# Four-layer graph network: neighbour aggregation, edge messages, gated update, layer norms

A Trainium2 kernel in raw Bass, and a series of changes to it. Each change is traced through the code, then its result is given.

The 50000 node rows are handled as NG = 131 groups of 384, and each phase (plain, normalised, edge, gate) walks its groups through `each_group`: an unrolled head, a `Fori` loop of four groups per turn, and an unrolled tail. SP loads and stores rows, Pool gathers messages by index, PE transposes, aggregates and convolves into PSUM, ScalarE evacuates PSUM and applies functions, and VectorE does elementwise work and statistics. SBUF buffers rotate over `SLOTS = 4` slots, or over two turns. Order comes from counting semaphores: `Group.wait` for group g asks for base + g + 1, with base starting at `CREDIT`. In the gate phase a group is finished over several later steps, with an inner norm at lag 1 and an outer norm at a longer lag that `both_norms` takes from `GATE_LAGS`; inside the loop `exists` is always true.

## The inputs

The reference program's inputs, by name, type and shape:

~~~text
x: float32 [50000, 128]
src: int32 [25000]
dst: int32 [25000]
edge_attr_64: float32 [25000, 64]
L0_gnn_W1_l: float32 [128, 128]
L0_gnn_W1_r: float32 [128, 128]
L0_gnn_b1: float32 [128]
L0_gnn_W2_l: float32 [128, 128]
L0_gnn_W2_r: float32 [128, 128]
L0_gnn_b2: float32 [128]
L1_gnn_W_neigh1: float32 [128, 128]
L1_gnn_b_neigh1: float32 [128]
L1_gnn_W_self1: float32 [128, 128]
L1_gnn_b_self1: float32 [128]
L1_gnn_W_neigh2: float32 [128, 128]
L1_gnn_b_neigh2: float32 [128]
L1_gnn_W_self2: float32 [128, 128]
L1_gnn_b_self2: float32 [128]
L2_gnn_W1_l: float32 [128, 128]
L2_gnn_W1_r: float32 [128, 128]
L2_gnn_b1: float32 [128]
L2_gnn_W2_l: float32 [128, 128]
L2_gnn_W2_r: float32 [128, 128]
L2_gnn_b2: float32 [128]
L3_gnn_W1: float32 [320, 128]
L3_gnn_b1: float32 [128]
L3_gnn_W2: float32 [128, 128]
L3_gnn_b2: float32 [128]
L3_gnn_Wg: float32 [256, 128]
L3_gnn_bg: float32 [128]
L3_gnn_Wt: float32 [256, 128]
L3_gnn_bt: float32 [128]
L3_gnn_gamma: float32 [128]
L3_gnn_beta: float32 [128]
~~~

## The kernel

This version passes the check below. Parts that the changes do not touch are left out, as marked.

~~~python
from contextlib import ExitStack
import concourse.bass as bass
from concourse import mybir
F32 = mybir.dt.float32
BF16 = mybir.dt.bfloat16
I32 = mybir.dt.int32
ALU = mybir.AluOpType
ACT = mybir.ActivationFunctionType
AX_X = mybir.AxisListType.X
P = 128
N, D, E, DE = 50000, 128, 25000, 64
TILES = 3
GN = TILES * P
NG = -(-N // GN)
NP = NG * GN
WIN = GN // 2
HALF = WIN // TILES
NW = 2 * NG
WT = -(-NW // P)
ROW = -(-E // P)
EP = ROW * P
EPAD = EP + 2 * P
CH = 4
NEG = EP // P // CH
OUTSIDE = 1 << 20
SLOTS = 4
LEAD = 3
GATE_LAGS = (0, 1, 2, 4, 5)
LN_EPS, NORM_EPS = 1e-5, 1e-12
CREDIT = 4
WEIGHTS = ["L0_gnn_W1_l", "L0_gnn_W1_r", "L0_gnn_W2_l", "L0_gnn_W2_r",
           "L1_gnn_W_neigh1", "L1_gnn_W_self1", "L1_gnn_W_neigh2", "L1_gnn_W_self2",
           "L2_gnn_W1_l", "L2_gnn_W1_r", "L2_gnn_W2_l", "L2_gnn_W2_r",
           "W1_src", "W1_dst", "W1_edge", "L3_gnn_W2", "Wg_self", "Wt_self", "Wg_agg", "Wt_agg"]
BIASES = ["L0_gnn_b1", "L0_gnn_b2", "L1_gnn_b_neigh1", "L1_gnn_b_neigh2", "L2_gnn_b1", "L2_gnn_b2",
          "L3_gnn_b2", "L3_gnn_bg", "L3_gnn_bt",
          "L1_gnn_b_self1", "L1_gnn_b_self2", "L3_gnn_gamma", "L3_gnn_beta"]
NB = 9
class Count:
    def __init__(self, sem, unit=1, start=0):
        self.sem, self.unit, self.base = sem, unit, start
class Group:
    def __init__(self, eng, it, c, kept):
        self.eng, self.it, self.c, self.kept = eng, it, c, kept
    def __add__(self, k):
        return Group(self.eng, self.it, self.c + k, self.kept)
    def __sub__(self, k):
        return self + -k
    @property
    def slot(self):
        return self.c % SLOTS
    @property
    def turn(self):
        return self.c % 2
    @property
    def number(self):
        return self.c if self.it is None else self.it * SLOTS + self.c
    def exists(self, n=NG):
        return self.it is not None or 0 <= self.c < n
    def value(self, unit, const):
        if self.it is None:
            return const
        if (unit, const) not in self.kept:
            self.kept[unit, const] = self.eng.snap(self.it * unit + const)
        return self.kept[unit, const]
    def wait(self, count, ago=0):
        const = count.base + count.unit * (self.c + 1 - ago)
        self.eng.wait_ge(count.sem, self.value(SLOTS * count.unit, const))
    def wait_slot(self, counts, ago=0):
        count = counts[self.slot]
        const = count.base + count.unit * (self.c // SLOTS + 1 - ago)
        self.eng.wait_ge(count.sem, self.value(count.unit, const))
def each_group(eng, n, ahead, step, behind=0):
    from_loop, loops = -(-behind // SLOTS), (n - ahead) // SLOTS
    for c in range(SLOTS * from_loop):
        step(Group(eng, None, c, {}))
    with eng.Fori(from_loop, loops) as it:
        kept = {}
        for c in range(SLOTS):
            step(Group(eng, it, c, kept))
    for c in range(SLOTS * loops, n + behind):
        step(Group(eng, None, c, {}))
def first(eng, c):
    return Group(eng, None, c, {})
def gnn_kernel(nc, x, src_flat, dst_flat, dst_before, dst_after, edge_cols, edge_attr, weights,
               biases, b1_col, out):
    ctx = ExitStack()
    with ctx:
        def sb(name, shape, dt=F32):
            return ctx.enter_context(nc.sbuf_tensor(name, shape, dt))
        def sem(name):
            return ctx.enter_context(nc.semaphore(name))
        def count(name, start=CREDIT):
            return Count(sem(name), 1, start)
        def ring(name, unit, start=0):
            return [Count(sem(f"{name}{s}"), unit, start) for s in range(SLOTS)]
        h1, x1, h2, x2, h3, x3 = [nc.dram_tensor(n, (NP, D), F32, kind="Internal").ap()
                                  for n in ("h1", "x1", "h2", "x2", "h3", "x3")]
        message_rows = nc.dram_tensor("message_rows", (EPAD, D), F32, kind="Internal").ap()
        inv_flat = nc.dram_tensor("inv_flat", (EPAD, 1), F32, kind="Internal").ap()
# ... lines 101 to 155 left out
        pair = [ctx.enter_context(nc.psum_tensor(f"banks{2 * i}", [P, 1024], F32)) for i in range(4)]
        bank = [pair[i // 2][:, 512 * (i % 2):512 * (i % 2) + 512] for i in range(8)]
        def w(name):
            k = WEIGHTS.index(name)
            return w_sb[:, k * P:(k + 1) * P]
        def b(name):
            k = BIASES.index(name)
            return b_sb[:, k * P:(k + 1) * P]
        def tiles(ap):
            return ap.rearrange("p (t f) -> p t f", t=TILES)
# ... lines 166 to 231 left out
        PHASES = [
# ... lines 233 to 241 left out
        NODE = [idx_set, own_turned, own_kept, agg_made, spread_set, out_made]
        UNIT = [agg_kept_a, sq_done, root_done, cap_done, rinv_done]
        NORM = [sum_res, stats_done, mv_done]
        STEPS = {
# ... lines 246 to 252 left out
        ACT_COUNTS = [idx_set, own_kept, agg_kept_a, sq_done, root_done, std_done, relu_done, hidden_done,
                      gates_done, done_a]
        DVE_COUNTS = [spread_set, agg_kept_v, cap_done, rinv_done, sum_res, shift_done,
                      stats_done, mv_done, rstd_done, done_v, diff_done, gated_done, upd_done,
                      inner_stats, inner_mean, mean_done, variances_set, gamma_done]
        PE_COUNTS = [own_turned, agg_made, out_made, messages_made]
        POOL_COUNTS = [beta_done, powers_done]
# ... lines 260 to 276 left out
        def both_norms(g):
            inner, outer = ((g - lag).exists() for lag in GATE_LAGS[1::2])
            return slice(0 if inner else 1, 2 if outer else 1) if inner or outer else None
        def of_group(table, g):
            rows = table.shape[0] // GN * GN
            return table[0:rows, :].rearrange("(g p t) f -> p g (t f)", p=P, t=TILES)[
                :, bass.ds(g.number, 1), :].rearrange("p g f -> p (g f)")
# ... lines 284 to 307 left out
        class Extra:
# ... lines 309 to 332 left out
            def wait(self, *counted):
                eng = self.eng
                item = eng.snap(self.item, min_val=1, max_val=1 << 20)
                values = [eng.snap(item * unit) for _, unit in counted]
                for (one, _), value in zip(counted, values):
                    eng.wait_ge(one, value)
                eng.sem_inc(self.passed, 1)
        dst_i = sb("dst_i", [P, ROW], I32)
# ... lines 341 to 384 left out
        LOADS = [(dst_i[:, :], dst_flat[0:EP, :].rearrange("(p k) o -> p (k o)", p=P)),
# ... lines 386 to 389 left out
        def _(sp):
# ... lines 391 to 401 left out
            for c in out_left:
                sp.sem_inc(c.sem, 16)
            tails = [0]
            def load_pieces(pieces, into):
# ... lines 406 to 410 left out
            def load(g, table, tile, into):
                if table is x and g.it is None and g.c == NG - 1:
                    load_pieces(last_pieces(x, tile), into)
                else:
                    sp.dma_start(tile, of_group(table, g)).then_inc(into.sem, 16)
            def stores_landed(n):
                for s, c in enumerate(out_left):
                    sp.wait_ge(c.sem, c.base + c.unit * len(range(s, n, SLOTS)))
                sp.sem_inc(phase_done, 1)
            def node_phase(phase):
                last_reads = [diff_done, beta_done] if phase["kind"] == "gate" else [own_turned]
                result, late = {"relu": (relu_done, 1), "unit": (done_v, 2), "unit_ln": (done_v, 4),
                                "ln": (done_a, 4), "gate": (done_a, 6)}[phase["kind"]]
                def loads(g):
                    for last_read in last_reads:
                        g.wait(last_read, ago=SLOTS)
                    load(g, phase["own"], own[:, g.slot, :], own_in[g.slot])
                    if phase["res"] is not None:
                        g.wait(sum_res, ago=SLOTS)
                        load(g, phase["res"], res[:, g.slot, :], res_in[g.slot])
                def step(g):
                    if (g + LEAD).exists():
                        loads(g + LEAD)
                    if (g - late).exists():
                        store(g - late)
                def store(g):
                    g.wait(result)
                    if phase["out"] is out and g.it is None and g.c == NG - 1:
                        (tile, rows), (tile_rest, rows_rest) = last_pieces(out, done[:, g.slot, :])
                        sp.dma_start(rows, tile).then_inc(tail_out, 16)
                        sp.dma_start(rows_rest, tile_rest).then_inc(out_left[g.slot].sem, 16)
                        sp.wait_ge(tail_out, 16)
                    else:
                        sp.dma_start(of_group(phase["out"], g), done[:, g.slot, :]) \
                            .then_inc(out_left[g.slot].sem, 16)
                for c in range(LEAD):
                    loads(first(sp, c))
                each_group(sp, NG, LEAD + 1, step, behind=late)
                stores_landed(NG)
            def edge_phase():
                def loads(g):
                    g.wait(own_turned, ago=SLOTS)
                    into = own_in[g.slot]
                    if g.it is None and g.c == NEG - 1:
                        at = g.c * CH * P
                        whole, rest = divmod(E - at, P)
                        split = at + whole * P
                        load_pieces(((e_attr[:, g.slot, 0:whole, :],
                                      edge_attr[at:split, :].rearrange("(c p) f -> p c f", p=P)),
                                     (e_attr[0:rest, g.slot, whole, :], edge_attr[split:E, :])), into)
                    else:
                        sp.dma_start(e_attr[:, g.slot, :, :], of_chunks(edge_attr, g)).then_inc(into.sem, 16)
                def step(g):
                    if (g + LEAD).exists(NEG):
                        loads(g + LEAD)
                    g.wait(done_v)
                    sp.dma_start(of_chunks(message_rows, g), e_out[:, g.slot, :, :]) \
                        .then_inc(out_left[g.slot].sem, 16)
                for c in range(LEAD):
                    loads(first(sp, c))
                each_group(sp, NEG, LEAD + 1, step)
                stores_landed(NEG)
            walk(sp, lambda phase: edge_phase() if phase["kind"] == "edge" else node_phase(phase))
        @block.gpsimd
        def _(pool):
# ... lines 476 to 481 left out
            pool.iota(base_i[:, :], pattern=[[WIN, NW]], base=0, channel_multiplier=0)
            pool.iota(part_i[:, :], pattern=[[1, 1]], base=0, channel_multiplier=1).then_inc(shaped, 1)
            pool.memset(ident[:, :], 0.0).then_inc(shaped, 1)
            pool.memset(ones_row[:, :], 1.0)
# ... lines 486 to 493 left out
            pool.affine_select(out=ident[:, :], in_=ident[:, :], compare_op=ALU.not_equal, fill=1.0,
                               base=0, pattern=[[-1, P]], channel_multiplier=1).then_inc(shaped, 1)
            def fetch(into, table, at, bound, counted):
                pool.indirect_dma_start(into, None, table, bass.IndirectOffsetOnAxis(ap=at, axis=0),
                                        bounds_check=bound, oob_is_err=False) \
                    .then_inc(counted, 16)
# ... lines 500 to 510 left out
            def node_phase(phase, extra_rounds):
                table = message_rows if phase["kind"] == "gate" else phase["own"]
                bound = (E if phase["kind"] == "gate" else N) - 1
                def gather(g):
                    g.wait(idx_set)
                    g.wait(agg_made, ago=SLOTS)
                    pool.sem_inc(gathers_begun, 1)
                    for k in range(2):
                        fetch(msg[:, g.slot, k, :], table, idx[:, g.slot, k:k + 1], bound, msg_in[g.slot].sem)
                def more(g):
                    for k in range(2):
                        extra.rounds(g, k, lambda r, window: fetch_round(r, window))
                def fetch_round(r, window):
                    start = pool.value_load(start_row[:, bass.ds(window, 1)], min_val=0, max_val=EP)
                    at = nc.s_assert_within(start + r * P + P, 0, EPAD - P)
                    extra.wait((more_used, 1))
                    pool.dma_start(x_dst[:, :], dst_flat[bass.ds(at, P), :]).then_inc(more_at, 16)
                    pool.dma_start(x_inv[:, :], inv_flat[bass.ds(at, P), :]).then_inc(more_at, 16)
                    if phase["kind"] == "gate":
                        pool.dma_start(x_msg[:, :], message_rows[bass.ds(at, P), :]).then_inc(more_at, 16)
                        extra.wait((more_at, 48))
                        pool.dma_start(x_src[:, :], src_flat[bass.ds(at, P), :]).then_inc(more_in, 16)
                    else:
                        pool.dma_start(x_src[:, :], src_flat[bass.ds(at, P), :]).then_inc(more_at, 16)
                        extra.wait((more_at, 48))
                        fetch(x_msg[:, :], table, x_src[:, :], N - 1, more_in)
                def add_beta(g):
                    g.wait_slot(own_in)
                    g.wait(sum_res, ago=SLOTS)
                    beta = b("L3_gnn_beta").rearrange("p (o f) -> p o f", o=1).to_broadcast([P, TILES, P])
                    pool.tensor_tensor(tiles(hb[:, g.slot, :]), tiles(own[:, g.slot, :]), beta, ALU.add) \
                        .then_inc(beta_done.sem, 1)
                def raise_variances(g):
                    which = both_norms(g)
                    if which is None:
                        return
                    g.wait(variances_set)
                    pool.tensor_tensor(powers[:, g.slot, which, :], variances[:, g.slot, which, :],
                                       minus_half[:, which, :], ALU.pow).then_inc(powers_done.sem, 1)
                def step(g):
                    if (g + LEAD).exists():
                        gather(g + LEAD)
                    if extra_rounds and (g + 1).exists():
                        more(g + 1)
                    if phase["kind"] == "gate":
                        if (g + 1).exists():
                            add_beta(g + 1)
                        raise_variances(g)
                if phase["kind"] == "gate":
                    add_beta(first(pool, 0))
                    pool.sem_inc(powers_done.sem, 1)
                for c in range(LEAD):
                    gather(first(pool, c))
                if extra_rounds:
                    more(first(pool, 0))
                each_group(pool, NG, LEAD, step, behind=GATE_LAGS[-1] if phase["kind"] == "gate" else 0)
            def edge_phase():
                def gathers(g):
                    g.wait(idx_set)
                    g.wait(own_turned, ago=SLOTS)
                    pool.sem_inc(gathers_begun, 1)
                    for c in range(CH):
                        for k, rows in enumerate((hs, hd)):
                            at = k * CH + c
                            fetch(rows[:, g.slot, c, :], x3, idx[:, g.slot, at:at + 1], N - 1,
                                  hs_in[g.slot].sem)
                each_group(pool, NEG, 0, gathers)
            walk(pool, lambda phase: edge_phase() if phase["kind"] == "edge" else
                 extra.choose(lambda extra_rounds: node_phase(phase, extra_rounds)))
        @block.scalar
        def _(act):
            for c in ACT_COUNTS:
                act.sem_inc(c.sem, CREDIT)
            act.wait_ge(tables_ready, 1)
            act.activation(root[:, 0, :], eps_ln[:, :].to_broadcast([P, TILES]), ACT.Sqrt).then_inc(table_in, 1)
            act.wait_ge(table_in, 1)
            def node_phase(phase):
                kind = phase["kind"]
                table = t_pos if kind == "gate" else t_src
                def stage(g):
                    act.activation(idx[:, g.slot, 0:2], table[:, bass.ds(g.number * 2, 2)], ACT.Copy) \
                        .then_inc(idx_set.sem, 1)
                def keep(g):
                    g.wait(own_turned)
                    g.wait(out_made, ago=2)
                    act.activation(own_t[:, g.turn, :], bank[g.turn][:, 0:GN], ACT.Copy).then_inc(own_kept.sem, 1)
                    if kind != "relu":
                        g.wait(agg_made)
                        act.activation(agg_t[:, g.turn, :], bank[2 + g.turn][:, 0:GN], ACT.Copy) \
                            .then_inc(agg_kept_a.sem, 1)
                def relu(g):
                    g.wait(out_made)
                    g.wait_slot(out_left, ago=1)
                    act.activation(done[:, g.slot, :], bank[4 + g.turn][:, 0:GN], ACT.Relu) \
                        .then_inc(relu_done.sem, 1)
                def norms(g):
                    made = bank[4 + g.turn][:, 0:GN]
                    g.wait(out_made)
                    g.wait(done_v if kind == "unit" else sum_res, ago=SLOTS)
                    act.activation(positive[:, g.slot, :], made, ACT.Relu)
                    for t in range(TILES):
                        squared = act.activation(squares[:, g.turn, t * P:(t + 1) * P], made[:, t * P:(t + 1) * P], ACT.Square,
                                                 accum_out=sumsq[:, g.slot, t:t + 1])
                    squared.then_inc(sq_done.sem, 1)
                    g.wait(sq_done)
                    act.activation(root[:, g.slot, :], sumsq[:, g.slot, :], ACT.Sqrt).then_inc(root_done.sem, 1)
                def deviation(g):
                    g.wait(mv_done)
                    act.activation(root_ln[:, g.slot, :], mv[:, g.slot, :, 1], ACT.Sqrt, bias=eps_ln[:, :]) \
                        .then_inc(std_done.sem, 1)
                def gates(g):
                    g.wait(out_made)
                    g.wait(upd_done, ago=2)
                    made = pair[2 + g.turn][:, 0:TILES * 2 * P].rearrange("p (t k f) -> p t k f", t=TILES, k=2)
                    act.activation(tiles(gate[:, g.turn, :]), made[:, :, 0, :], ACT.Sigmoid)
                    act.activation(tiles(trans[:, g.turn, :]), made[:, :, 1, :], ACT.Tanh) \
                        .then_inc(gates_done.sem, 1)
                def sum_squares(g):
                    g.wait(mean_done)
                    for t in range(TILES):
                        tile = slice(t * P, (t + 1) * P)
                        squared = act.activation(squares[:, g.turn, tile], y_all[:, g.slot, tile], ACT.Square,
                                                 bias=less_mean[:, g.slot, t:t + 1],
                                                 accum_out=sumsq[:, g.slot, t:t + 1])
                    squared.then_inc(sq_done.sem, 1)
                def normalise(g):
                    g.wait(shift_done)
                    g.wait_slot(out_left, ago=1)
                    scale = powers[:, (g + 4).slot, 1, :] if kind == "gate" else rstd[:, g.slot, :]
                    for t in range(TILES):
                        tile = slice(t * P, (t + 1) * P)
                        last = act.activation(done[:, g.slot, tile], y_all[:, g.slot, tile], ACT.Identity,
                                              scale=scale[:, t:t + 1], bias=shift[:, g.slot, t:t + 1])
                    last.then_inc(done_a.sem, 1)
                def step(g):
                    if (g + 1).exists():
                        keep(g + 1)
                    if (g + SLOTS).exists():
                        g.wait(agg_made)
                        stage(g + SLOTS)
                    late = {"ln": 1, "unit_ln": 2}.get(kind)
                    if late and (g - late).exists():
                        deviation(g - late)
                    if g.exists() and kind != "ln":
                        {"relu": relu, "unit": norms, "unit_ln": norms, "gate": gates}[kind](g)
                    if kind == "gate" and (g - 3).exists():
                        sum_squares(g - 3)
                    result = {"ln": 2, "gate": 5}.get(kind)
                    if result and (g - result).exists():
                        normalise(g - result)
                for c in range(SLOTS):
                    stage(first(act, c))
                keep(first(act, 0))
                each_group(act, NG, SLOTS, step, behind={"ln": 2, "unit_ln": 3, "gate": 5}.get(kind, 0))
            def edge_phase():
                def stage(g):
                    act.activation(idx[:, g.slot, :], e_idx[:, bass.ds(g.number * 2 * CH, 2 * CH)], ACT.Copy) \
                        .then_inc(idx_set.sem, 1)
                def keep(g):
                    g.wait(own_turned)
                    g.wait(out_made, ago=2)
                    act.activation(hs_t[:, g.turn, :], bank[g.turn], ACT.Copy).then_inc(own_kept.sem, 1)
                def step(g):
                    if (g + 1).exists(NEG):
                        keep(g + 1)
                    if (g + SLOTS).exists(NEG):
                        g.wait(own_turned)
                        stage(g + SLOTS)
                    g.wait(out_made)
                    g.wait(messages_made, ago=2)
                    act.activation(hidden_t[:, g.turn, :], bank[6], ACT.Silu, bias=b1_sb[:, :]) \
                        .then_inc(hidden_done.sem, 1)
                for c in range(SLOTS):
                    stage(first(act, c))
                keep(first(act, 0))
                each_group(act, NEG, SLOTS, step)
            walk(act, lambda phase: edge_phase() if phase["kind"] == "edge" else node_phase(phase))
        @block.tensor
        def _(pe):
            for c in PE_COUNTS:
                pe.sem_inc(c.sem, CREDIT)
            pe.wait_ge(shaped, 4)
            pe.wait_ge(cols_ready, 1)
# ... lines 694 to 702 left out
            for k in range(4):
                for t in range(WT):
                    source = by_win[:, k, t, :] if k < 3 else win_inv[:, t, :]
                    turned = pe.transpose(bank[2 + k][:, t * P:(t + 1) * P], source, ident[:, :])
            turned.then_inc(prep_t, 1)
# ... lines 708 to 714 left out
            def node_phase(phase, extra_rounds):
                kind = phase["kind"]
                def front(g):
                    g.wait_slot(own_in)
                    g.wait(own_kept, ago=2)
                    for t in range(TILES):
                        turned = pe.transpose(bank[g.turn][:, t * P:(t + 1) * P],
                                              own[:, g.slot, t * P:(t + 1) * P], ident[:, :])
                    turned.then_inc(own_turned.sem, 1)
                    g.wait_slot(msg_in)
                    g.wait(spread_set)
                    g.wait(agg_kept_v if kind == "relu" else agg_kept_a, ago=2)
                    agg = tiles(bank[2 + g.turn][:, 0:GN])
                    half = [agg[:, :, k * HALF:(k + 1) * HALF] for k in range(2)]
                    pe.matmul(half[0], msg[:, g.slot, 0, :], spread[:, g.slot, 0, :], start=True, stop=False)
                    if extra_rounds:
                        for k in range(2):
                            extra.rounds(g, k, lambda r, window: add_round(half[k]))
                    pe.matmul(half[1], msg[:, g.slot, 1, :], spread[:, g.slot, 1, :], start=False,
                              stop=True).then_inc(agg_made.sem, 1)
                def add_round(sums):
                    extra.wait((more_in, 16), (more_spread, 1))
                    pe.matmul(sums, x_msg[:, :], x_spread[:, :], start=False, stop=False) \
                        .then_inc(more_used, 1)
                def convolve(g):
                    g.wait(own_kept)
                    g.wait(agg_kept_v if kind == "relu" else agg_kept_a)
                    g.wait({"relu": relu_done, "unit": sq_done, "unit_ln": sq_done, "ln": sum_res}[kind], ago=2)
                    o = bank[4 + g.turn][:, 0:GN]
                    pe.matmul(o, ones_b[:, :], bias_conv[:, phase["bias"], :], start=True, stop=False)
                    for t in range(TILES):
                        tile = slice(t * P, (t + 1) * P)
                        pe.matmul(o[:, tile], own_t[:, g.turn, tile], w(phase["wr"]), start=False, stop=False)
                        made = pe.matmul(o[:, tile], agg_t[:, g.turn, tile], w(phase["wl"]), start=False,
                                         stop=t == TILES - 1)
                    made.then_inc(out_made.sem, 1)
                def gates(g):
                    g.wait(own_kept)
                    g.wait(agg_kept_a)
                    g.wait(gates_done, ago=2)
                    o = pair[2 + g.turn]
                    pe.matmul(o[:, 0:4 * P], ones_b[:, :], bias_gate[:, :, :], start=True, stop=False)
                    pe.matmul(o[:, 4 * P:6 * P], ones_b[:, :], bias_gate[:, 0, :], start=True, stop=False)
                    k = WEIGHTS.index("Wg_self") * P
                    for t in range(TILES):
                        tile = slice(t * P, (t + 1) * P)
                        both = o[:, 2 * t * P:2 * (t + 1) * P]
                        pe.matmul(both, own_t[:, g.turn, tile], w_sb[:, k:k + 2 * P], start=False, stop=False)
                        made = pe.matmul(both, agg_t[:, g.turn, tile], w_sb[:, k + 2 * P:k + 4 * P],
                                         start=False, stop=t > 0)
                    made.then_inc(out_made.sem, 1)
                def step(g):
                    if (g + 1).exists():
                        front(g + 1)
                    (gates if kind == "gate" else convolve)(g)
                front(first(pe, 0))
                each_group(pe, NG, 1, step)
            def edge_phase():
                def front(g):
                    g.wait_slot(own_in)
                    g.wait_slot(hs_in)
                    g.wait(own_kept, ago=2)
                    g.wait(agg_kept_v, ago=2)
                    for c in range(CH):
                        chunk = slice(c * P, (c + 1) * P)
                        pe.transpose(bank[g.turn][:, chunk], hs[:, g.slot, c, :], ident[:, :])
                        pe.transpose(bank[2 + g.turn][:, chunk], hd[:, g.slot, c, :], ident[:, :])
                        turned = pe.transpose(bank[4 + g.turn][0:DE, chunk], e_attr[:, g.slot, c, :], ident[:, :])
                    turned.then_inc(own_turned.sem, 1)
                def hidden(g):
                    g.wait(own_kept)
                    g.wait(agg_kept_v)
                    g.wait(hidden_done, ago=1)
                    pe.matmul(bank[6], w("W1_src"), hs_t[:, g.turn, :], start=True, stop=False)
                    pe.matmul(bank[6], w("W1_dst"), hd_t[:, g.turn, :], start=False, stop=False)
                    pe.matmul(bank[6], w("W1_edge")[0:DE, :], ea_t[:, g.turn, :], start=False, stop=True) \
                        .then_inc(out_made.sem, 1)
                def messages(g):
                    g.wait(hidden_done)
                    g.wait(done_v, ago=1)
                    pe.matmul(bank[7], ones_b[:, :], bias_edge[:, :], start=True, stop=False)
                    for c in range(CH):
                        chunk = slice(c * P, (c + 1) * P)
                        made = pe.matmul(bank[7][:, chunk], hidden_t[:, g.turn, chunk], w("L3_gnn_W2"),
                                         start=False, stop=c == CH - 1)
                    made.then_inc(messages_made.sem, 1)
                def step(g):
                    if (g + 1).exists(NEG):
                        front(g + 1)
                    hidden(g)
                    messages(g)
                front(first(pe, 0))
                each_group(pe, NEG, 1, step)
# ... lines 808 to 810 left out
        def _(v):
# ... lines 812 to 814 left out
            def then(ins):
                ins.then_inc(prep_v, 1)
                steps[0] += 1
                v.wait_ge(prep_v, steps[0])
# ... lines 819 to 916 left out
            def more(g):
                for k in range(2):
                    extra.rounds(g, k, spread_round)
            def inc(ins, counted):
                ins.then_inc(counted.sem, 1)
            def node_phase(phase, extra_rounds):
# ... lines 923 to 929 left out
                def build_both(g):
                    build(g, 0)
                    inc(build(g, 1), spread_set)
                def keep(g):
                    if kind == "relu":
                        g.wait(agg_made)
                        g.wait(out_made, ago=2)
                        inc(v.tensor_copy(agg_t[:, g.turn, :], bank[2 + g.turn][:, 0:GN]), agg_kept_v)
                def cap_norms(g):
                    inc(v.tensor_scalar(capped[:, :], root[:, g.slot, :], NORM_EPS, None, ALU.max), cap_done)
                def invert_norms(g):
                    g.wait(cap_done)
                    inc(v.reciprocal(rinv[:, :], capped[:, :]), rinv_done)
# ... lines 943 to 957 left out
                def add_residual(g):
                    g.wait_slot(res_in)
                    g.wait(done_a, ago=SLOTS)
                    g.wait(out_made)
                    inc(v.tensor_tensor(y_all[:, g.slot, :], bank[4 + g.turn][:, 0:GN], res[:, g.slot, :], ALU.add),
                        sum_res)
# ... lines 964 to 968 left out
                def take_moments(g, to, source, counted):
                    for t in range(TILES):
                        last = v.bn_aggr(to[:, g.slot, t, :], source[:, g.slot, t, :])
                    inc(last, counted)
                def invert_deviation(g):
                    g.wait(std_done)
                    inc(v.reciprocal(rstd[:, g.slot, :], root_ln[:, g.slot, :]), rstd_done)
                def normalise(g):
                    g.wait(rstd_done)
                    g.wait_slot(out_left, ago=1)
                    for t in range(TILES):
                        tile = slice(t * P, (t + 1) * P)
                        last = v.tensor_scalar(done[:, g.slot, tile], y_all[:, g.slot, tile], mv[:, g.slot, t, 0:1],
                                               rstd[:, g.slot, t:t + 1], ALU.subtract, ALU.mult)
                    inc(last, done_v)
                def shift_rows(g):
                    g.wait(rstd_done)
                    inc(v.scalar_tensor_tensor(shift[:, g.slot, :], mv[:, g.slot, :, 0], -1.0, rstd[:, g.slot, :],
                                               ALU.mult, ALU.mult), shift_done)
# ... lines 988 to 1030 left out
                    if g.exists():
                        take_stats(g, y_all, stats, sum_res, stats_done)
                def gate_step(g, build_first, build_second):
                    h, gt, tr, u = own[:, g.slot, :], gate[:, g.turn, :], trans[:, g.turn, :], u_all[:, g.slot, :]
                    if (g - 1).exists():
                        (g - 1).wait(inner_stats)
                    if g.exists():
                        g.wait(gates_done)
                        inc(v.tensor_tensor(u, h, tr, ALU.subtract), diff_done)
                    if (g - 5).exists():
                        outer_shift(g - 5)
                    if (g - 1).exists():
                        take_moments(g - 1, mv_in, stats_in, inner_mean)
                    if g.exists():
                        g.wait(diff_done)
                        inc(v.tensor_tensor(u, u, gt, ALU.mult), gated_done)
                    build_first()
                    if g.exists():
                        g.wait(gated_done)
                        inc(v.tensor_tensor(u, u, tr, ALU.add), upd_done)
                    set_variances(g)
                    if (g - 1).exists():
                        scale_by_gamma(g - 1)
                    if g.exists():
                        take_stats(g, u_all, stats_in, upd_done, inner_stats)
                    if (g - 2).exists():
                        add_own(g - 2)
                    build_second()
                    if (g - 2).exists():
                        (g - 2).wait(sum_res)
                        inc(v.tensor_scalar(less_mean[:, (g - 2).slot, :], sums[:, (g - 2).slot, :], -1.0 / D, None,
                                            ALU.mult), mean_done)
                def set_variances(g):
                    inner, outer = g - 1, g - 4
                    last = None
                    if inner.exists():
                        inner.wait(inner_mean)
                        last = v.tensor_scalar(variances[:, g.slot, 0, :], mv_in[:, inner.slot, :, 1], LN_EPS, None,
                                               ALU.add)
                    if outer.exists():
                        outer.wait(sq_done)
                        last = v.tensor_scalar(variances[:, g.slot, 1, :], sumsq[:, outer.slot, :], 1.0 / D, LN_EPS,
                                               ALU.mult, ALU.add)
                    if last is not None:
                        inc(last, variances_set)
                def scale_by_gamma(g):
                    u = u_all[:, g.slot, :]
                    for t in range(TILES):
                        tile = slice(t * P, (t + 1) * P)
                        last = v.scalar_tensor_tensor(u[:, tile], u[:, tile], mv_in[:, g.slot, t, 0:1],
                                                      b("L3_gnn_gamma"), ALU.subtract, ALU.mult)
                    inc(last, gamma_done)
                def add_own(g):
                    g.wait(gamma_done)
                    g.wait(beta_done)
                    (g + 1).wait(powers_done)
                    g.wait(done_a, ago=SLOTS)
                    for t in range(TILES):
                        tile = slice(t * P, (t + 1) * P)
                        last = v.scalar_tensor_tensor(y_all[:, g.slot, tile], u_all[:, g.slot, tile],
                                                      powers[:, (g + 1).slot, 0, t:t + 1], hb[:, g.slot, tile],
                                                      ALU.mult, ALU.add, accum_out=sums[:, g.slot, t:t + 1])
                    inc(last, sum_res)
                def outer_shift(g):
                    (g + 4).wait(powers_done)
                    inc(v.tensor_tensor(shift[:, g.slot, :], less_mean[:, g.slot, :], powers[:, (g + 4).slot, 1, :],
                                        ALU.mult), shift_done)
                def step(g):
                    ahead = (g + LEAD).exists()
                    def build_first():
                        if ahead:
                            build(g + LEAD, 0)
                    def build_second():
                        if ahead:
                            inc(build(g + LEAD, 1), spread_set)
                    if extra_rounds and (g + 1).exists():
                        more(g + 1)
                    if kind == "relu":
                        build_first()
                        build_second()
                        if (g + 1).exists():
                            keep(g + 1)
                    else:
                        {"unit": unit_step, "unit_ln": unit_ln_step, "ln": ln_step,
                         "gate": gate_step}[kind](g, build_first, build_second)
                if kind == "gate":
                    v.sem_inc(variances_set.sem, 1)
                for c in range(LEAD):
                    build_both(first(v, c))
                if extra_rounds:
                    more(first(v, 0))
                keep(first(v, 0))
                each_group(v, NG, LEAD, step, behind={"unit": 1, "unit_ln": 3, "ln": 2, "gate": 5}.get(kind, 0))
            def edge_phase():
                def keep(g):
                    g.wait(own_turned)
                    g.wait(out_made, ago=2)
                    v.tensor_copy(hd_t[:, g.turn, :], bank[2 + g.turn])
                    inc(v.tensor_copy(ea_t[:, g.turn, :], bank[4 + g.turn][0:DE, :]), agg_kept_v)
                def step(g):
                    if (g + 1).exists(NEG):
                        keep(g + 1)
                    g.wait(messages_made)
                    g.wait_slot(out_left, ago=1)
                    inc(v.tensor_copy(e_out[:, g.slot, :, :].rearrange("p c f -> p (c f)"), bank[7]), done_v)
                keep(first(v, 0))
                each_group(v, NEG, 1, step)
            walk(v, lambda phase: edge_phase() if phase["kind"] == "edge" else
                 extra.choose(lambda extra_rounds: node_phase(phase, extra_rounds)))
def kernel(**inputs):
    import numpy as _np
    import concourse.bacc as _bacc
    from concourse import mybir as _mybir
    from concourse.bass_utils import run_bass_kernel_spmd as _run
    a = {name: _np.ascontiguousarray(value) for name, value in inputs.items()}
    dst = _np.concatenate([a["dst"], _np.full(EPAD - E, NP, a["dst"].dtype)])
    src = _np.concatenate([a["src"], _np.zeros(EPAD - E, a["src"].dtype)])
    before = _np.concatenate([_np.full(1, -1, dst.dtype), dst[:EP - 1]])
    def columns(edges):
        return edges[:EP].reshape(NEG, CH, P).transpose(2, 0, 1)
# ... lines 1151 to 1154 left out
    turned = [n for n in WEIGHTS if n.startswith(("L1_", "L2_"))]
    weights = [made[n] if n in made else a[n].T if n in turned else a[n] for n in WEIGHTS]
    feeds = {
        "x": a["x"], "src_flat": src.reshape(-1, 1), "dst_flat": dst.reshape(-1, 1),
# ... lines 1159 to 1161 left out
        "biases": _np.tile(_np.concatenate([a[n] for n in BIASES])[None, :], (P, 1)),
# ... lines 1163 to 1166 left out
    for name, value in feeds.items():
        value = _np.ascontiguousarray(value)
        arrays[f"in_{name}"] = value
        args.append(nc.dram_tensor(f"in_{name}", value.shape, _mybir.dt.from_np(value.dtype),
                                   kind="ExternalInput").ap())
    out = nc.dram_tensor("out_x", (N, D), F32, kind="ExternalOutput").ap()
# ... lines 1173 to 1175 left out
~~~

## The check

Each version is built for the chip and then run in the instruction-level simulator with its race detector on. The run must end, and the outputs must be finite and agree with the reference within bounds. A version can fail by a data race (a PSUM bank conflict among them), a semaphore race, a deadlock, NaN or inf, wrong values, a read of memory that it has not written, or a refusal by the build. The simulator fills memory that was never written with NaN and refuses most reads of bytes that still belong to an earlier tile.

## Change 1, to the kernel above

~~~diff
--- before.py
+++ after.py
@@ -25,7 +25,7 @@
 OUTSIDE = 1 << 20
 SLOTS = 4
 LEAD = 3
-GATE_LAGS = (0, 1, 2, 4, 5)
+GATE_LAGS = (0, 1, 2, 3, 4)
 LN_EPS, NORM_EPS = 1e-5, 1e-12
 CREDIT = 4
 WEIGHTS = ["L0_gnn_W1_l", "L0_gnn_W1_r", "L0_gnn_W2_l", "L0_gnn_W2_r",
@@ -419,8 +419,8 @@
                 sp.sem_inc(phase_done, 1)
             def node_phase(phase):
                 last_reads = [diff_done, beta_done] if phase["kind"] == "gate" else [own_turned]
-                result, late = {"relu": (relu_done, 1), "unit": (done_v, 2), "unit_ln": (done_v, 4),
-                                "ln": (done_a, 4), "gate": (done_a, 6)}[phase["kind"]]
+                result, late = {"relu": (relu_done, 0), "unit": (done_v, 1), "unit_ln": (done_v, 3),
+                                "ln": (done_a, 2), "gate": (done_a, 4)}[phase["kind"]]
                 def loads(g):
                     for last_read in last_reads:
                         g.wait(last_read, ago=SLOTS)
@@ -543,6 +543,7 @@
                 def raise_variances(g):
                     which = both_norms(g)
                     if which is None:
+                        pool.sem_inc(powers_done.sem, 1)
                         return
                     g.wait(variances_set)
                     pool.tensor_tensor(powers[:, g.slot, which, :], variances[:, g.slot, which, :],
@@ -558,7 +559,6 @@
                         raise_variances(g)
                 if phase["kind"] == "gate":
                     add_beta(first(pool, 0))
-                    pool.sem_inc(powers_done.sem, 1)
                 for c in range(LEAD):
                     gather(first(pool, c))
                 if extra_rounds:
@@ -636,13 +636,15 @@
                 def normalise(g):
                     g.wait(shift_done)
                     g.wait_slot(out_left, ago=1)
-                    scale = powers[:, (g + 4).slot, 1, :] if kind == "gate" else rstd[:, g.slot, :]
+                    scale = powers[:, (g + 3).slot, 1, :] if kind == "gate" else rstd[:, g.slot, :]
                     for t in range(TILES):
                         tile = slice(t * P, (t + 1) * P)
                         last = act.activation(done[:, g.slot, tile], y_all[:, g.slot, tile], ACT.Identity,
                                               scale=scale[:, t:t + 1], bias=shift[:, g.slot, t:t + 1])
                     last.then_inc(done_a.sem, 1)
                 def step(g):
+                    if kind == "gate" and (g - 3).exists():
+                        sum_squares(g - 3)
                     if (g + 1).exists():
                         keep(g + 1)
                     if (g + SLOTS).exists():
@@ -653,15 +655,13 @@
                         deviation(g - late)
                     if g.exists() and kind != "ln":
                         {"relu": relu, "unit": norms, "unit_ln": norms, "gate": gates}[kind](g)
-                    if kind == "gate" and (g - 3).exists():
-                        sum_squares(g - 3)
-                    result = {"ln": 2, "gate": 5}.get(kind)
+                    result = {"ln": 2, "gate": 4}.get(kind)
                     if result and (g - result).exists():
                         normalise(g - result)
                 for c in range(SLOTS):
                     stage(first(act, c))
                 keep(first(act, 0))
-                each_group(act, NG, SLOTS, step, behind={"ln": 2, "unit_ln": 3, "gate": 5}.get(kind, 0))
+                each_group(act, NG, SLOTS, step, behind={"ln": 2, "unit_ln": 3, "gate": 4}.get(kind, 0))
             def edge_phase():
                 def stage(g):
                     act.activation(idx[:, g.slot, :], e_idx[:, bass.ds(g.number * 2 * CH, 2 * CH)], ACT.Copy) \
@@ -1037,8 +1037,8 @@
                     if g.exists():
                         g.wait(gates_done)
                         inc(v.tensor_tensor(u, h, tr, ALU.subtract), diff_done)
-                    if (g - 5).exists():
-                        outer_shift(g - 5)
+                    if (g - 4).exists():
+                        outer_shift(g - 4)
                     if (g - 1).exists():
                         take_moments(g - 1, mv_in, stats_in, inner_mean)
                     if g.exists():
@@ -1061,7 +1061,7 @@
                         inc(v.tensor_scalar(less_mean[:, (g - 2).slot, :], sums[:, (g - 2).slot, :], -1.0 / D, None,
                                             ALU.mult), mean_done)
                 def set_variances(g):
-                    inner, outer = g - 1, g - 4
+                    inner, outer = g - 1, g - 3
                     last = None
                     if inner.exists():
                         inner.wait(inner_mean)
@@ -1071,7 +1071,9 @@
                         outer.wait(sq_done)
                         last = v.tensor_scalar(variances[:, g.slot, 1, :], sumsq[:, outer.slot, :], 1.0 / D, LN_EPS,
                                                ALU.mult, ALU.add)
-                    if last is not None:
+                    if last is None:
+                        v.sem_inc(variances_set.sem, 1)
+                    else:
                         inc(last, variances_set)
                 def scale_by_gamma(g):
                     u = u_all[:, g.slot, :]
@@ -1092,8 +1094,8 @@
                                                       ALU.mult, ALU.add, accum_out=sums[:, g.slot, t:t + 1])
                     inc(last, sum_res)
                 def outer_shift(g):
-                    (g + 4).wait(powers_done)
-                    inc(v.tensor_tensor(shift[:, g.slot, :], less_mean[:, g.slot, :], powers[:, (g + 4).slot, 1, :],
+                    (g + 3).wait(powers_done)
+                    inc(v.tensor_tensor(shift[:, g.slot, :], less_mean[:, g.slot, :], powers[:, (g + 3).slot, 1, :],
                                         ALU.mult), shift_done)
                 def step(g):
                     ahead = (g + LEAD).exists()
@@ -1113,14 +1115,12 @@
                     else:
                         {"unit": unit_step, "unit_ln": unit_ln_step, "ln": ln_step,
                          "gate": gate_step}[kind](g, build_first, build_second)
-                if kind == "gate":
-                    v.sem_inc(variances_set.sem, 1)
                 for c in range(LEAD):
                     build_both(first(v, c))
                 if extra_rounds:
                     more(first(v, 0))
                 keep(first(v, 0))
-                each_group(v, NG, LEAD, step, behind={"unit": 1, "unit_ln": 3, "ln": 2, "gate": 5}.get(kind, 0))
+                each_group(v, NG, LEAD, step, behind={"unit": 1, "unit_ln": 3, "ln": 2, "gate": 4}.get(kind, 0))
             def edge_phase():
                 def keep(g):
                     g.wait(own_turned)
~~~

The change shortens the gate phase's outer lags by one, moves `sum_squares` to the head of the scalar step, stores results earlier, and counts norm-less steps inside `raise_variances` and `set_variances`. Two things are to be checked: whether each wait on `powers_done` passes only after the `ALU.pow` it names has finished writing `powers`, and whether `variances_set` rises exactly once per group that `raise_variances` waits for.

Pool runs steps 0 to 134 (131 groups plus `behind` 4). `both_norms(g)` looks at g - 1 and g - 3, so it returns `None` at step 0 and again at step 134, where 133 and 131 do not exist. `powers_done` therefore rises by `pool.sem_inc` at step 0, by the `ALU.pow` of steps 1 to 133, and by `pool.sem_inc` at step 134. `outer_shift(130)` waits for group 133, which is base + 134.

In step 134 the gather, `more` and `add_beta` are all skipped, so that `sem_inc` directly follows the pow of step 133. The Trainium skill's PSUM page says that a sequencer's increment waits only for earlier instructions to be dispatched. With base + 133 counted, the `sem_inc` can supply base + 134 while that pow is still writing `powers[:, 1, 1, :]`, which `outer_shift(130)` then reads.

`variances_set` rises once in each vector step 0 to 134, and `raise_variances` waits for groups 1 to 133, so its counts match. The wait on `powers_done` has two possible increments to satisfy it.

Verdict: it fails with a semaphore race.

Result: the version failed with a semaphore race.

~~~text
SemaphoreRace: DVE (I-27592) waits for semaphore $182 powers_done >= 138, which can be met by Pool (I-9757) (incremented it to 138) and also by Pool (I-9758) (incremented it to 139): on hardware the wait may pass after either.
~~~

## Change 2, to the kernel above

~~~diff
--- before.py
+++ after.py
@@ -25,7 +25,7 @@
 OUTSIDE = 1 << 20
 SLOTS = 4
 LEAD = 3
-GATE_LAGS = (0, 1, 2, 4, 5)
+GATE_LAGS = (0, 1, 2, 3, 4)
 LN_EPS, NORM_EPS = 1e-5, 1e-12
 CREDIT = 4
 WEIGHTS = ["L0_gnn_W1_l", "L0_gnn_W1_r", "L0_gnn_W2_l", "L0_gnn_W2_r",
@@ -419,8 +419,8 @@
                 sp.sem_inc(phase_done, 1)
             def node_phase(phase):
                 last_reads = [diff_done, beta_done] if phase["kind"] == "gate" else [own_turned]
-                result, late = {"relu": (relu_done, 1), "unit": (done_v, 2), "unit_ln": (done_v, 4),
-                                "ln": (done_a, 4), "gate": (done_a, 6)}[phase["kind"]]
+                result, late = {"relu": (relu_done, 0), "unit": (done_v, 1), "unit_ln": (done_v, 3),
+                                "ln": (done_a, 2), "gate": (done_a, 4)}[phase["kind"]]
                 def loads(g):
                     for last_read in last_reads:
                         g.wait(last_read, ago=SLOTS)
@@ -636,13 +636,15 @@
                 def normalise(g):
                     g.wait(shift_done)
                     g.wait_slot(out_left, ago=1)
-                    scale = powers[:, (g + 4).slot, 1, :] if kind == "gate" else rstd[:, g.slot, :]
+                    scale = powers[:, (g + 3).slot, 1, :] if kind == "gate" else rstd[:, g.slot, :]
                     for t in range(TILES):
                         tile = slice(t * P, (t + 1) * P)
                         last = act.activation(done[:, g.slot, tile], y_all[:, g.slot, tile], ACT.Identity,
                                               scale=scale[:, t:t + 1], bias=shift[:, g.slot, t:t + 1])
                     last.then_inc(done_a.sem, 1)
                 def step(g):
+                    if kind == "gate" and (g - 3).exists():
+                        sum_squares(g - 3)
                     if (g + 1).exists():
                         keep(g + 1)
                     if (g + SLOTS).exists():
@@ -653,15 +655,13 @@
                         deviation(g - late)
                     if g.exists() and kind != "ln":
                         {"relu": relu, "unit": norms, "unit_ln": norms, "gate": gates}[kind](g)
-                    if kind == "gate" and (g - 3).exists():
-                        sum_squares(g - 3)
-                    result = {"ln": 2, "gate": 5}.get(kind)
+                    result = {"ln": 2, "gate": 4}.get(kind)
                     if result and (g - result).exists():
                         normalise(g - result)
                 for c in range(SLOTS):
                     stage(first(act, c))
                 keep(first(act, 0))
-                each_group(act, NG, SLOTS, step, behind={"ln": 2, "unit_ln": 3, "gate": 5}.get(kind, 0))
+                each_group(act, NG, SLOTS, step, behind={"ln": 2, "unit_ln": 3, "gate": 4}.get(kind, 0))
             def edge_phase():
                 def stage(g):
                     act.activation(idx[:, g.slot, :], e_idx[:, bass.ds(g.number * 2 * CH, 2 * CH)], ACT.Copy) \
@@ -1037,8 +1037,8 @@
                     if g.exists():
                         g.wait(gates_done)
                         inc(v.tensor_tensor(u, h, tr, ALU.subtract), diff_done)
-                    if (g - 5).exists():
-                        outer_shift(g - 5)
+                    if (g - 4).exists():
+                        outer_shift(g - 4)
                     if (g - 1).exists():
                         take_moments(g - 1, mv_in, stats_in, inner_mean)
                     if g.exists():
@@ -1061,7 +1061,7 @@
                         inc(v.tensor_scalar(less_mean[:, (g - 2).slot, :], sums[:, (g - 2).slot, :], -1.0 / D, None,
                                             ALU.mult), mean_done)
                 def set_variances(g):
-                    inner, outer = g - 1, g - 4
+                    inner, outer = g - 1, g - 3
                     last = None
                     if inner.exists():
                         inner.wait(inner_mean)
@@ -1071,7 +1071,9 @@
                         outer.wait(sq_done)
                         last = v.tensor_scalar(variances[:, g.slot, 1, :], sumsq[:, outer.slot, :], 1.0 / D, LN_EPS,
                                                ALU.mult, ALU.add)
-                    if last is not None:
+                    if last is None:
+                        v.sem_inc(variances_set.sem, 1)
+                    else:
                         inc(last, variances_set)
                 def scale_by_gamma(g):
                     u = u_all[:, g.slot, :]
@@ -1092,8 +1094,8 @@
                                                       ALU.mult, ALU.add, accum_out=sums[:, g.slot, t:t + 1])
                     inc(last, sum_res)
                 def outer_shift(g):
-                    (g + 4).wait(powers_done)
-                    inc(v.tensor_tensor(shift[:, g.slot, :], less_mean[:, g.slot, :], powers[:, (g + 4).slot, 1, :],
+                    (g + 3).wait(powers_done)
+                    inc(v.tensor_tensor(shift[:, g.slot, :], less_mean[:, g.slot, :], powers[:, (g + 3).slot, 1, :],
                                         ALU.mult), shift_done)
                 def step(g):
                     ahead = (g + LEAD).exists()
@@ -1120,7 +1122,7 @@
                 if extra_rounds:
                     more(first(v, 0))
                 keep(first(v, 0))
-                each_group(v, NG, LEAD, step, behind={"unit": 1, "unit_ln": 3, "ln": 2, "gate": 5}.get(kind, 0))
+                each_group(v, NG, LEAD, step, behind={"unit": 1, "unit_ln": 3, "ln": 2, "gate": 4}.get(kind, 0))
             def edge_phase():
                 def keep(g):
                     g.wait(own_turned)
~~~

The change shortens the gate phase's outer lags by one, moves `sum_squares` to the head of the scalar step, stores results earlier, and lets `set_variances` increment `variances_set` when it computes nothing. Two things are to be checked: whether `outer_shift` and `normalise` read the `powers` slot filled for their group, and whether a wait on `variances_set` passes only after that group's `variances` are written.

`GATE_LAGS[1::2]` is (1, 3), and `set_variances` uses `inner, outer = g - 1, g - 3`. Slot g + 3 of `powers`, column 1, thus holds group g's outer norm. `outer_shift` waits with `(g + 3).wait(powers_done)` and reads that slot, and `normalise` reads the same slot behind `shift_done`. The `powers_done` increment before Pool's steps stands for step 0, so this place holds.

`variances_set` rises once through `v.sem_inc(variances_set.sem, 1)` ahead of the vector steps. In step 0 neither -1 nor -3 exists, `last` is `None`, and the new branch raises it again. The count is base + 2 with nothing computed.

`raise_variances(1)` waits for exactly base + 2, and its pow reads `variances[:, 1, 0:1, :]`. That slot is first written by `set_variances(1)`, in vector step 1 behind `gates_done` and `inner_mean`. Extra rounds and the wait on `variances_set` aside, the last things Pool needs ahead of the pow are `agg_made` of group 0, `idx_set` of group 4 and group 2's load. Nothing holds it for `set_variances(1)`, so it reads bytes never written.

Verdict: it reads memory that it has not written, or goes out of bounds.

Result: the version read memory that it had not written, or went out of bounds.

~~~text
RuntimeError: Attempt to read data for sbuf tensor variances (id: 50) accessed memory that's uninitialized
~~~

## Change 3, to the kernel above

This one passes the check and is taken as given; a later change starts from it.

~~~diff
--- before.py
+++ after.py
@@ -25,7 +25,7 @@
 OUTSIDE = 1 << 20
 SLOTS = 4
 LEAD = 3
-GATE_LAGS = (0, 1, 2, 4, 5)
+GATE_LAGS = (0, 1, 2, 3, 4)
 LN_EPS, NORM_EPS = 1e-5, 1e-12
 CREDIT = 4
 WEIGHTS = ["L0_gnn_W1_l", "L0_gnn_W1_r", "L0_gnn_W2_l", "L0_gnn_W2_r",
@@ -419,8 +419,8 @@
                 sp.sem_inc(phase_done, 1)
             def node_phase(phase):
                 last_reads = [diff_done, beta_done] if phase["kind"] == "gate" else [own_turned]
-                result, late = {"relu": (relu_done, 1), "unit": (done_v, 2), "unit_ln": (done_v, 4),
-                                "ln": (done_a, 4), "gate": (done_a, 6)}[phase["kind"]]
+                result, late = {"relu": (relu_done, 0), "unit": (done_v, 1), "unit_ln": (done_v, 3),
+                                "ln": (done_a, 2), "gate": (done_a, 4)}[phase["kind"]]
                 def loads(g):
                     for last_read in last_reads:
                         g.wait(last_read, ago=SLOTS)
@@ -636,13 +636,15 @@
                 def normalise(g):
                     g.wait(shift_done)
                     g.wait_slot(out_left, ago=1)
-                    scale = powers[:, (g + 4).slot, 1, :] if kind == "gate" else rstd[:, g.slot, :]
+                    scale = powers[:, (g + 3).slot, 1, :] if kind == "gate" else rstd[:, g.slot, :]
                     for t in range(TILES):
                         tile = slice(t * P, (t + 1) * P)
                         last = act.activation(done[:, g.slot, tile], y_all[:, g.slot, tile], ACT.Identity,
                                               scale=scale[:, t:t + 1], bias=shift[:, g.slot, t:t + 1])
                     last.then_inc(done_a.sem, 1)
                 def step(g):
+                    if kind == "gate" and (g - 3).exists():
+                        sum_squares(g - 3)
                     if (g + 1).exists():
                         keep(g + 1)
                     if (g + SLOTS).exists():
@@ -653,9 +655,7 @@
                         deviation(g - late)
                     if g.exists() and kind != "ln":
                         {"relu": relu, "unit": norms, "unit_ln": norms, "gate": gates}[kind](g)
-                    if kind == "gate" and (g - 3).exists():
-                        sum_squares(g - 3)
-                    result = {"ln": 2, "gate": 5}.get(kind)
+                    result = {"ln": 2, "gate": 4}.get(kind)
                     if result and (g - result).exists():
                         normalise(g - result)
                 for c in range(SLOTS):
@@ -1037,8 +1037,8 @@
                     if g.exists():
                         g.wait(gates_done)
                         inc(v.tensor_tensor(u, h, tr, ALU.subtract), diff_done)
-                    if (g - 5).exists():
-                        outer_shift(g - 5)
+                    if (g - 4).exists():
+                        outer_shift(g - 4)
                     if (g - 1).exists():
                         take_moments(g - 1, mv_in, stats_in, inner_mean)
                     if g.exists():
@@ -1061,7 +1061,7 @@
                         inc(v.tensor_scalar(less_mean[:, (g - 2).slot, :], sums[:, (g - 2).slot, :], -1.0 / D, None,
                                             ALU.mult), mean_done)
                 def set_variances(g):
-                    inner, outer = g - 1, g - 4
+                    inner, outer = g - 1, g - 3
                     last = None
                     if inner.exists():
                         inner.wait(inner_mean)
@@ -1092,8 +1092,8 @@
                                                       ALU.mult, ALU.add, accum_out=sums[:, g.slot, t:t + 1])
                     inc(last, sum_res)
                 def outer_shift(g):
-                    (g + 4).wait(powers_done)
-                    inc(v.tensor_tensor(shift[:, g.slot, :], less_mean[:, g.slot, :], powers[:, (g + 4).slot, 1, :],
+                    (g + 3).wait(powers_done)
+                    inc(v.tensor_tensor(shift[:, g.slot, :], less_mean[:, g.slot, :], powers[:, (g + 3).slot, 1, :],
                                         ALU.mult), shift_done)
                 def step(g):
                     ahead = (g + LEAD).exists()
@@ -1120,7 +1120,7 @@
                 if extra_rounds:
                     more(first(v, 0))
                 keep(first(v, 0))
-                each_group(v, NG, LEAD, step, behind={"unit": 1, "unit_ln": 3, "ln": 2, "gate": 5}.get(kind, 0))
+                each_group(v, NG, LEAD, step, behind={"unit": 1, "unit_ln": 3, "ln": 2, "gate": 4}.get(kind, 0))
             def edge_phase():
                 def keep(g):
                     g.wait(own_turned)
~~~

## Change 4, to the kernel above

~~~diff
--- before.py
+++ after.py
@@ -63,9 +63,10 @@
         if (unit, const) not in self.kept:
             self.kept[unit, const] = self.eng.snap(self.it * unit + const)
         return self.kept[unit, const]
-    def wait(self, count, ago=0):
-        const = count.base + count.unit * (self.c + 1 - ago)
-        self.eng.wait_ge(count.sem, self.value(SLOTS * count.unit, const))
+    def wait(self, *counts, ago=0):
+        values = [self.value(SLOTS * count.unit, count.base + count.unit * (self.c + 1 - ago)) for count in counts]
+        for count, value in zip(counts, values):
+            self.eng.wait_ge(count.sem, value)
     def wait_slot(self, counts, ago=0):
         count = counts[self.slot]
         const = count.base + count.unit * (self.c // SLOTS + 1 - ago)
@@ -74,9 +75,9 @@
     from_loop, loops = -(-behind // SLOTS), (n - ahead) // SLOTS
     for c in range(SLOTS * from_loop):
         step(Group(eng, None, c, {}))
-    with eng.Fori(from_loop, loops) as it:
+    with eng.Fori(0, loops - from_loop) as it:
         kept = {}
-        for c in range(SLOTS):
+        for c in range(SLOTS * from_loop, SLOTS * (from_loop + 1)):
             step(Group(eng, it, c, kept))
     for c in range(SLOTS * loops, n + behind):
         step(Group(eng, None, c, {}))
~~~

The change lets `Group.wait` take several counts, computing all values before the waits, and starts the loop of `each_group` at zero with `c` offset by `SLOTS * from_loop`. Two things are to be checked: whether `number`, `slot`, `turn` and the wait values name the same groups as before on every loop turn, and whether every caller of `Group.wait` passes `ago` by keyword.

Before, a loop turn had `it` from `from_loop` to `loops` - 1 and `c` from 0 to 3. Now `it` starts at 0, runs `loops - from_loop` turns, and `c` starts at `SLOTS * from_loop`. `number` is `self.it * SLOTS + self.c`, so the 4 · `from_loop` taken from the first term returns in the second: the scalar gate loop has `it` 0 to 28 and `c` 8 to 11, groups 8 to 123. The offset is a multiple of 4, so `c % SLOTS` and `c % 2` keep `slot` and `turn`. In `wait`, the constant grows by unit · 4 · `from_loop` and the register term shrinks by the same amount. In `wait_slot`, `self.c // SLOTS` grows by `from_loop` and `it * unit` shrinks by unit · `from_loop`, for lagged groups as well.

The new signature collects positional arguments as counts. The printed callers each pass one count and write `ago=` by name, as in `g.wait(last_read, ago=SLOTS)`. With one count, the list holds one value and one `wait_ge` follows it, for the same semaphore and threshold.

Verdict: it passes the check.

Result: the version passed the check.

## Change 5, on top of change 3

~~~diff
--- before.py
+++ after.py
@@ -661,7 +661,7 @@
                 for c in range(SLOTS):
                     stage(first(act, c))
                 keep(first(act, 0))
-                each_group(act, NG, SLOTS, step, behind={"ln": 2, "unit_ln": 3, "gate": 5}.get(kind, 0))
+                each_group(act, NG, SLOTS, step, behind={"ln": 2, "unit_ln": 3, "gate": 4}.get(kind, 0))
             def edge_phase():
                 def stage(g):
                     act.activation(idx[:, g.slot, :], e_idx[:, bass.ds(g.number * 2 * CH, 2 * CH)], ACT.Copy) \
@@ -1037,8 +1037,8 @@
                     if g.exists():
                         g.wait(gates_done)
                         inc(v.tensor_tensor(u, h, tr, ALU.subtract), diff_done)
-                    if (g - 4).exists():
-                        outer_shift(g - 4)
+                    if (g - 5).exists():
+                        outer_shift(g - 5)
                     if (g - 1).exists():
                         take_moments(g - 1, mv_in, stats_in, inner_mean)
                     if g.exists():
~~~

The change sets the scalar `each_group` to `behind` 4 for the gate and moves the vector engine's `outer_shift` from `g - 4` to `g - 5`. Two things are to be checked: whether `outer_shift` runs for exactly groups 0 to `NG - 1` under the vector `each_group` with `behind` 4, and whether `shift_done` tells `normalise` that its own group's `shift` slot is written.

The vector `each_group` with `behind` 4 has head steps 0 to 3, loop steps 4 to 127 and tail steps 128 to 134. Inside the loop `exists` returns true whenever `it` is set. At step 4, `it` is 1 and `c` is 0, so `g - 5` has `c` = -5 and number -1, and `outer_shift(-1)` runs. The last step, 134, gives group 129, so the calls cover -1 to 129 and never 130.

`outer_shift(-1)` waits for `powers_done` of group 2, which Pool does supply. It then reads `less_mean` at slot -5 % 4 = 3. `less_mean` is written at the end of vector step g for group g - 2. By step 4 only groups 0 and 1 are written, in slots 0 and 1, and slot 3 gets its first write at the end of step 5. The instruction reads bytes never written.

For the second place, that same instruction raises `shift_done` to base + 1, the value `normalise(0)` waits for, although `shift[:, 0, :]` is not yet written for group 0. This second fault can only follow the increment, so the read of `less_mean` is met first.

Verdict: it reads memory that it has not written, or goes out of bounds.

Result: the version read memory that it had not written, or went out of bounds.

~~~text
RuntimeError: Attempt to read data for sbuf tensor less_mean (id: 41) accessed memory that's uninitialized
~~~
